# A change to a kernel

A Trainium2 kernel in raw Bass. Each change is traced through the code before it is run; then its result is given, and at the end why.

## The inputs

From the reference program:

~~~python
kernel_name = 'mk_xattn_ffn_d2_seqx_r4_0e161b'
~~~

The reference program's inputs, by name, type and shape:

~~~text
x: float32 [16, 128, 256]
ctx_1024: float32 [16, 128, 256]
mask_Bx1x1xS2_ik0: int32 [16, 1, 1, 128]
L0_xattn_Wq: float32 [256, 256]
L0_xattn_bq: float32 [256]
L0_xattn_Wk: float32 [256, 256]
L0_xattn_bk: float32 [256]
L0_xattn_Wv: float32 [256, 256]
L0_xattn_bv: float32 [256]
L0_xattn_gamma: float32 [256]
L0_xattn_beta: float32 [256]
L0_ffn_Wr: float32 [8, 256]
L0_ffn_br: float32 [8]
L0_ffn_Wl1: float32 [8, 256, 1024]
L0_ffn_bl1: float32 [8, 1024]
L0_ffn_Wl2: float32 [8, 512, 256]
L0_ffn_bl2: float32 [8, 256]
L0_ffn_biases_N: float32 [8]
L1_xattn_Wq: float32 [256, 1024]
L1_xattn_Wk: float32 [256, 1024]
L1_xattn_Wv: float32 [256, 1024]
L1_xattn_Wk_ip: float32 [256, 1024]
L1_xattn_Wv_ip: float32 [256, 1024]
L1_xattn_Wk_ap: float32 [256, 1024]
L1_xattn_Wv_ap: float32 [256, 1024]
L1_xattn_Wo: float32 [1024, 256]
L1_xattn_bo: float32 [256]
L1_xattn_rel_k: float32 [33, 64]
L1_xattn_rel_v: float32 [33, 64]
L1_xattn_alpha: float32 []
L1_xattn_beta: float32 []
L1_ffn_w1: float32 [1024, 256]
L1_ffn_conv_w: float32 [1024, 1, 3]
L1_ffn_conv_b: float32 [1024]
L1_ffn_w2: float32 [256, 1024]
~~~

## The kernel

This version passes the check below. Parts that the changes do not touch are left out, as marked.

~~~python
from contextlib import ExitStack
import numpy as np
import concourse.bass as bass
from concourse import mybir
F32 = mybir.dt.float32
BF16 = mybir.dt.bfloat16
I32 = mybir.dt.int32
U32 = mybir.dt.uint32
ALU = mybir.AluOpType
ACT = mybir.ActivationFunctionType
X = mybir.AxisListType.X
P = 128
NB = 16
D = 256
KD = D // P
NH = 16
DH0 = D // NH
STRIP = 32
HPT = P // STRIP
MT0 = NH // HPT
# ... lines 21 to 23 left out
EPS = 1e-5
TEXT, IMG = 77, 16
MAXREL = 16
NE = 8
TOPK = 2
HE = 512
KH = HE // P
ROWS_E = NB * P + P
N_TILES = (NB * P * TOPK + NE * (P - 1)) // P
class Link:
    def __init__(self, eng, sem, per):
        self.eng, self.sem, self.per, self.n, self.base = eng, sem, per, 0, 0
    def begin(self, b):
        self.base, self.n = b * self.per, 0
    def add(self, ins):
        ins.then_inc(self.sem, 1)
        self.n += 1
        assert self.n <= self.per, self.n
        return self.base + self.n
    def wait(self, count):
        apart(self.eng, self.sem, count)
# ... lines 45 to 48 left out
def since(eng, sem, count):
    if isinstance(count, int) and count <= 0:
        return
    eng.wait_ge(sem, count)
def apart(eng, sem, count):
    if not isinstance(count, int):
        count = eng.to_reg(count)
        eng.wait_ge(sem, 1)
    since(eng, sem, count)
# ... lines 58 to 82 left out
def layer0(nc, t, shared):
    with ExitStack() as ctx:
        early, used = shared["early"], [0]
        def sb(name, shape, dt=F32):
            n = int(np.prod(shape[1:]))
            if dt != F32 or used[0] + n > early.shape[1]:
                return ctx.enter_context(nc.sbuf_tensor(name, shape, dt))
            a = early[:, used[0]:used[0] + n]
            used[0] += n
            if len(shape) == 3:
                a = a.rearrange("p (a b) -> p a b", a=shape[1])
            if len(shape) == 4:
                a = a.rearrange("p (a b c) -> p a b c", a=shape[1], b=shape[2])
            return a
        def ps(name, shape, dt=F32):
            return ctx.enter_context(nc.psum_tensor(name, shape, dt))
        def sem(name):
            shared["semaphores"].append(nc.alloc_semaphore(name=name))
            return shared["semaphores"][-1]
# ... lines 102 to 105 left out
        ident, before, ones = cst("ident"), cst("before"), cst("ones")
        wq = sb("a_wq", [P, KD, MT0 * P])
        wk = sb("a_wk", [P, KD, MT0 * P])
        wv = sb("a_wv", [P, KD, D])
        wr = sb("a_wr", [P, KD, NE])
        bq = sb("a_bq", [P, MT0])
        bqs = sb("a_bqs", [P, MT0])
        bk = sb("a_bk", [P, MT0])
        bv = sb("a_bv", [P, D])
        gamma = sb("a_gamma", [P, D])
# ... lines 116 to 122 left out
        x_res = [sb(f"a_xr{p}", [P, D]) for p in range(2)]
        c_res = [sb(f"a_cr{p}", [P, D]) for p in range(2)]
        keep = [sb(f"a_keep{p}", [P, P]) for p in range(2)]
        stat = sb("a_stat", [P, 3, 6])
        agg = sb("a_agg", [P, 3, 2])
        rstd = sb("a_rstd", [P, 3, 2])
        xn = [sb(f"a_xn{p}", [P, D]) for p in range(2)]
# ... lines 130 to 143 stand in the diff
        score = sb("a_score", [P, NE])
        biased = sb("a_biased", [P, NE])
        best = sb("a_best", [P, 8])
        best_at = sb("a_best_at", [P, 8], U32)
# ... lines 148 to 171 left out
        S = [ps(f"a_S{j}", [P, MT0, P]) for j in range(HPT)]
        M = [ps(f"a_M{j}", [P, 512]) for j in range(2)]
        T = [ps(f"a_T{j}", [P, 512]) for j in range(2)]
        s_w = sem("a_weights")
        s_setup = sem("a_setup")
        s_bqs = sem("a_bqs")
# ... lines 178 to 184 stand in the diff
        s_pad = sem("a_pad")
        s_count = sem("a_count")
        l_norm, l_max, l_out, l_choose, l_list, l_fin = (sem("al_" + n) for n in "norm max out choose list final".split())
        l_norm2 = sem("al_norm2")
        l_pool = [sem(f"al_pool{k}") for k in range(3)]
        W = [(wq[:, :, :], t["L0_wqT"].rearrange("(k p) n -> p k n", p=P)),
# ... lines 191 to 194 left out
             (bv[:, :], t["L0_bv"].partition_broadcast(P)),
             (gamma[:, :], t["L0_gamma"].partition_broadcast(P)),
             (beta[:, :], t["L0_beta"].partition_broadcast(P)),
             (br[:, :], t["L0_br"].partition_broadcast(P)),
             (pick_bias[:, :], t["L0_pick_bias"].partition_broadcast(P)),
             (const[:, :], t["const"])]
        W_READY = 16 * len(W)
        def by_batch(steps):
            def run(eng):
                for b in range(4):
                    steps(b, b // 2, b % 2)
                with eng.Fori(2, NB // 2 - 2) as i:
# ... lines 207 to 211 left out
        def there(b):
            return not isinstance(b, int) or 0 <= b < NB
# ... lines 214 to 217 left out
        def _(sp):
            def store(b, p):
                sp.wait_ge(g["x1"], b + 1)
                sp.dma_start(rows_of(t["x1"], b), x1[p][:, :]).then_inc(s_x1out[p], 16)
# ... lines 222 to 229 left out
            def load_residual(b, p):
                since(sp, g["x1"], b - 1)
                sp.dma_start(x_res[p][:, :], rows_of(t["x"], b)).then_inc(s_res[p], 16)
# ... lines 233 to 249 left out
            for e in range(NE):
                n = sp.value_load(count_i[0:1, e:e + 1], min_val=0, max_val=NB * P)
                sp.dma_start(t["lists"][bass.ds(n + e * ROWS_E, P)], zeros[:, :]).then_inc(s_pad, 16)
# ... lines 253 to 256 left out
        def _(pool):
            nc.gpsimd.memset(zeros[:, :], 0.0).then_inc(s_setup, 1)
            nc.gpsimd.memset(shared["mhalf"][:, :], -0.5).then_inc(s_setup, 1)
            for p in range(2):
                nc.gpsimd.memset(va[p][:, :, :], 1.0).then_inc(s_setup, 1)
            pool.wait_ge(s_setup, 4)
            def inverse_std(link, eps, ready, done, b, k):
                apart(pool, ready, b + 1)
                link.begin(b)
                link(nc.gpsimd.tensor_scalar(rstd[:, k, 0:1], agg[:, k, 1:2], eps, None, ALU.add))
                nc.gpsimd.tensor_tensor(rstd[:, k, 1:2], rstd[:, k, 0:1], shared["mhalf"][:, :], ALU.pow).then_inc(done, 1)
            links = [Link(pool, l, 1) for l in l_pool]
            def std(n, b):
                eps, var, done = ((EPS, "var", "rstd"), (EPS0, "var1", "rstd1"), (EPS, "var2", "rstd2"))[n]
                inverse_std(links[n], eps, g[var], g[done], b, n)
            def residual(b, i, p):
                pool.wait_ge(s_res[p], 32 * (i + 1))
                nc.gpsimd.tensor_tensor(c_res[p][:, :], c_res[p][:, :], bv[:, :], ALU.add)
                nc.gpsimd.tensor_tensor(x_res[p][:, :], x_res[p][:, :], beta[:, :], ALU.add).then_inc(g["res"], 1)
            def scatter(b, p):
                apart(pool, g["slot"], b + 1)
                for k in range(TOPK):
                    nc.gpsimd.indirect_dma_start(t["lists"], bass.IndirectOffsetOnAxis(slot_i[p][:, k:k + 1], 0),
                                                 xn1[p][:, :], None).then_inc(s_sc[p], 16)
            for b in range(3):
                std(0, b)
# ... lines 283 to 292 stand in the diff
                    residual(b + 1, i + p, 1 - p)
                if there(b - 2):
                    scatter(b - 2, p)
# ... lines 296 to 299 left out
        def _(act):
# ... lines 301 to 304 left out
            nc.scalar.activation(bqs[:, :], bq[:, :], ACT.Copy, scale=SCALE0).then_inc(s_bqs, 1)
            act.wait_ge(s_bqs, 1)
            act.wait_ge(s_setup, 4)
            def project(b, p):
                act.wait_ge(g["t_mm"], b + 1)
                since(act, g["v_mm"], b - 1)
                nc.scalar.activation(tT[p][:, :, :], T[0][:, :].rearrange("p (c n) -> p c n", c=4), ACT.Copy).then_inc(g["t_sb"], 1)
            def queries(b, p):
                act.wait_ge(g["q_mm"], b + 1)
                since(act, g["s_mm"], b)
                for m in range(MT0):
                    ins = nc.scalar.activation(qT[:, m, :], M[0][:, m * P:(m + 1) * P], ACT.Identity,
                                               bias=bqs[:, m:m + 1], scale=SCALE0)
                ins.then_inc(g["q_sb"], 1)
            def values(b, p):
                act.wait_ge(g["v_mm"], b + 1)
                since(act, g["pv_mm"], 4 * (b - 1))
                nc.scalar.activation(va[p][:, :, 0:DH0], M[0][:, 0:D].rearrange("p (h d) -> p h d", h=NH), ACT.Copy)\
                    .then_inc(g["v_sb"], 1)
            def exps(b, p, h):
                act.wait_ge(g["s_sub"], 2 * b + h + 1)
                nc.scalar.activation(soft[p][h][:, :, :, :], soft[p][h][:, :, :, :], ACT.Exp).then_inc(g["s_exp"], 1)
            def probs(b, k):
                act.wait_ge(g["p_mm"], 4 * b + k + 1)
# ... lines 329 to 334 stand in the diff
                nc.scalar.activation(xn1T[:, :, :], T[1][:, 0:D].rearrange("p (c n) -> p c n", c=KD), ACT.Copy).then_inc(g["t1_sb"], 1)
            def exp_scores(b):
                act.wait_ge(g["score"], b + 1)
# ... lines 338 to 340 left out
            queries(0, 0)
            values(0, 0)
            project(1, 1)
# ... lines 344 to 349 stand in the diff
                    exp_scores(b - 2)
                if there(b + 1):
                    values(b + 1, 1 - p)
                if there(b + 2):
                    project(b + 2, p)
                if there(b):
                    for k in range(HPT):
                        probs(b, k)
                if there(b - 1):
                    next_rows(b - 1)
                if there(b + 1):
# ... lines 361 to 364 left out
        def _(pe):
            pe.wait_ge(s_w, W_READY)
            def transposes(b, i, p):
# ... lines 368 to 374 stand in the diff
                    ins = nc.tensor.transpose(T[0][:, (KD + c) * P:(KD + c + 1) * P], c_in[p][:, c * P:(c + 1) * P], ident)
                ins.then_inc(g["t_mm"], 1)
            def strips(out, w, src, done):
                for m in range(MT0):
# ... lines 379 to 382 left out
            def queries(b, p):
                pe.wait_ge(g["t_sb"], b + 1)
                since(pe, g["v_sb"], b)
# ... lines 386 to 392 stand in the diff
                for c in range(KD):
                    ins = nc.tensor.matmul(M[0][:, 0:D], tT[p][:, KD + c, :], wv[:, c, :], start=(c == 0), stop=(c == KD - 1))
                ins.then_inc(g["v_mm"], 1)
            def scores(b, p):
                pe.wait_ge(g["q_sb"], b + 1)
                pe.wait_ge(g["k_sb"], b + 1)
                since(pe, g["s_sub"], 2 * b)
                for m in range(MT0):
                    for j in range(HPT):
                        r = slice(j * STRIP, (j + 1) * STRIP)
                        ins = nc.tensor.matmul(S[j][:, m, :], qT[r, m, :], kT[r, m, :], start=True, stop=True)
                ins.then_inc(g["s_mm"], 1)
            def probabilities(b, p, k):
                pe.wait_ge(g["s_exp"], 2 * b + k // 2 + 1)
                bank = (T[0], M[0])[k % 2]
                if k > 1:
                    pe.wait_ge(g["p_sb"], 4 * b + k - 1)
                if k == 0 and there(b + 2):
                    pe.wait_ge(g["t_sb"], b + 3)
                if k == 1 and there(b + 1):
                    pe.wait_ge(g["v_sb"], b + 2)
                for m in range(MT0):
                    ins = nc.tensor.transpose(bank[:, m * P:(m + 1) * P], soft[p][k // 2][:, k % 2, m, :], ident)
                ins.then_inc(g["p_mm"], 1)
            def attend(b, p, k):
# ... lines 418 to 431 stand in the diff
                for c in range(KD):
                    ins = nc.tensor.transpose(T[1][:, c * P:(c + 1) * P], xn1[p][:, c * P:(c + 1) * P], ident)
                ins.then_inc(g["t1_mm"], 1)
            def router(b):
                pe.wait_ge(g["t1_sb"], b + 1)
                for c in range(KD):
                    ins = nc.tensor.matmul(T[1][:, D:D + NE], xn1T[:, c, :], wr[:, c, :], start=(c == 0), stop=(c == KD - 1))
                ins.then_inc(g["r_mm"], 1)
            def places(b):
                pe.wait_ge(g["chosen"], b + 1)
                nc.tensor.matmul(T[1][:, D + NE:D + 2 * NE], before, chosen[:, :], start=True, stop=True)
                nc.tensor.matmul(T[1][:, D + 2 * NE:D + 3 * NE], ones, chosen[:, :], start=True, stop=True)\
# ... lines 444 to 447 left out
            values(0, 0)
            transposes(1, 0, 1)
            scores(0, 0)
# ... lines 451 to 456 stand in the diff
                    transposes(b + 2, i + 1, p)
                if there(b + 1):
                    scores(b + 1, 1 - p)
                if there(b - 2):
                    places(b - 2)
                if there(b):
                    probabilities(b, p, 0)
                for k in range(HPT):
                    if k + 1 < HPT and there(b):
                        probabilities(b, p, k + 1)
                    if k == HPT - 1 and there(b - 1):
                        next_rows(b - 1, 1 - p)
                    if there(b):
                        attend(b, p, k)
                if there(b - 1):
# ... lines 472 to 474 left out
        def _(dve):
# ... lines 476 to 481 left out
            onehot, slots, weights = shared["onehot"], shared["slots"], shared["weights"]
# ... lines 483 to 488 left out
            def keep_mask(b, p):
                since(dve, g["k_sb"], b - 1)
                nc.vector.tensor_scalar(keep[p][:, :], mask_in[p][:, :], 0.0, cst("aug"), ALU.not_equal, ALU.not_equal)\
                    .then_inc(g["keep"], 1)
            def norm_var(done):
                norm.wait(done)
                nc.vector.bn_aggr(agg[:, 0, :], stat[:, 0, :]).then_inc(g["var"], 1)
            def norm_rows(b, p):
                dve.wait_ge(g["rstd"], b + 1)
                since(dve, g["t_mm"], b - 1)
                nc.vector.tensor_scalar(xn[p][:, :], x_in[p][:, :], agg[:, 0, 0:1], rstd[:, 0, 1:2], ALU.subtract, ALU.mult)\
                    .then_inc(g["xn"], 1)
# ... lines 501 to 504 left out
            def keys(b, p):
                dve.wait_ge(g["k_mm"], b + 1)
                since(dve, g["s_mm"], b)
                dve.wait_ge(g["keep"], b + 1)
                for m in range(MT0):
                    ins = nc.vector.scalar_tensor_tensor(kT[:, m, :], M[1][:, m * P:(m + 1) * P], bk[:, m:m + 1],
                                                         keep[p][:, :], ALU.add, ALU.mult)
                ins.then_inc(g["k_sb"], 1)
            def maxima(b):
                most.begin(b)
                dve.wait_ge(g["s_mm"], b + 1)
# ... lines 516 to 522 left out
            def less_max(b, p, h, done):
                most.wait(done[h])
                since(dve, g["p_mm"], 4 * (b - 1))
                for u in range(HPT // 2):
                    j = h * (HPT // 2) + u
# ... lines 528 to 545 stand in the diff
            def out_stats(done):
                out.wait(done)
                return out.add(nc.vector.bn_stats(stat[:, 1, :], attf))
            def out_var(done):
                apart(dve, l_out, done)
# ... lines 551 to 561 stand in the diff
                norm_2.begin(b)
                norm_2(nc.vector.bn_stats(stat[:, 2, :], x1[p][:, :]))
                nc.vector.bn_aggr(agg[:, 2, :], stat[:, 2, :]).then_inc(g["var2"], 1)
            def rows_normal(b, i, p):
                dve.wait_ge(g["rstd2"], b + 1)
                since(dve, s_sc[p], 32 * i)
                nc.vector.tensor_scalar(xn1[p][:, :], x1[p][:, :], agg[:, 2, 0:1], rstd[:, 2, 1:2], ALU.subtract, ALU.mult)\
                    .then_inc(g["xn1"], 1)
            def choose_score(b):
                pick.begin(b)
                dve.wait_ge(g["r_mm"], b + 1)
                since(dve, g["esc"], b)
                return pick.add(nc.vector.tensor_tensor(score[:, :], T[1][:, D:D + NE], br[:, :], ALU.add))
            def choose_biased(done):
                pick.wait(done)
                nc.vector.tensor_reduce(negmax[:, :], score[:, :], X, ALU.max, negate=True).then_inc(g["score"], 1)
                return pick.add(nc.vector.tensor_tensor(biased[:, :], score[:, :], pick_bias[:, :], ALU.add))
            def choose_best(done):
                pick.wait(done)
                return pick.add(nc.vector.max(best[:, :], biased[:, :]))
            def choose_index(done):
                pick.wait(done)
                return pick.add(nc.vector.max_index(best_at[:, :], best[:, :], biased[:, :]))
# ... lines 585 to 593 left out
            def list_counts(b):
                place.begin(b)
                dve.wait_ge(g["pos_mm"], b + 1)
                done = place.add(nc.vector.tensor_tensor(at_row[:, :], T[1][:, D + NE:D + 2 * NE], base[:, :], ALU.add))
                nc.vector.tensor_tensor(base[:, :], T[1][:, D + 2 * NE:D + 3 * NE], base[:, :], ALU.add).then_inc(g["prefix"], 1)
                return done
            def list_rows(b, done):
                place.wait(done)
                return place.add(nc.vector.tensor_tensor(picked_row[:, :, :], hot(b),
                                                         at_row[:, :].unsqueeze(1).to_broadcast([P, TOPK, NE]), ALU.mult))
            def list_sums(b, done):
                place.wait(done)
                row = slots[:, bass.ds(b, 1), :].rearrange("p o k -> p (o k)")
                return place.add(nc.vector.tensor_reduce(row, picked_row[:, :, :], X, ALU.add))
            def list_slots(b, i, p, done):
                since(dve, s_sc[p], 32 * i)
                place.wait(done)
                row = slots[:, bass.ds(b, 1), :].rearrange("p o k -> p (o k)")
                nc.vector.tensor_copy(slot_i[p][:, :], row).then_inc(g["slot"], 1)
# ... lines 613 to 615 left out
            keys(0, 0)
            done = maxima(0)
            for h in range(2):
                less_max(0, 0, h, done)
# ... lines 620 to 656 stand in the diff
                    less_max(b + 1, 1 - p, 0, most_done)
                if behind:
                    rows_normal(b - 1, i - 1 + p, 1 - p)
                if lists:
                    row = list_counts(b - 2)
# ... lines 662 to 676 stand in the diff
            chances = cmpt[:, 0:NB * TOPK, :]
            fin(nc.vector.tensor_tensor(chances.rearrange("p (b k) e -> p b k e", b=NB), onehot[:, :, :, :],
                                        escore[:, :, :].unsqueeze(2).to_broadcast([P, NB, TOPK, NE]), ALU.mult))
            fin(nc.vector.tensor_reduce(val[:, :, :].rearrange("p b k -> p (b k)"), chances, X, ALU.add))
            fin(nc.vector.tensor_tensor(tot[:, :], val[:, :, 0], val[:, :, 1], ALU.add))
            fin(nc.vector.reciprocal(rtot[:, :], tot[:, :]))
            fin(nc.vector.tensor_tensor(weights[:, :, :], val[:, :, :], rtot[:, :].unsqueeze(2).to_broadcast([P, NB, TOPK]), ALU.mult))
            dve.wait_ge(g["slot"], NB)
            dve.wait_ge(g["prefix"], NB)
            fin(nc.vector.tensor_tensor(count[:, :], base[:, :], cst("list"), ALU.subtract))
# ... lines 687 to 690 left out
            fin(nc.vector.tensor_tensor(cmp8[:, :, :], cst("upto").rearrange("p (a b) -> p a b", a=NE),
                                        ntile[:, :].unsqueeze(1).to_broadcast([P, NE, NE]), ALU.mult))
            fin(nc.vector.tensor_reduce(tile_end[:, :], cmp8[:, :, :], X, ALU.add))
            fin(nc.vector.tensor_tensor(tile_start[:, :], tile_end[:, :], ntile[:, :], ALU.subtract))
            fin(nc.vector.scalar_tensor_tensor(shift[:, :], tile_start[:, :], -float(P), cst("list"), ALU.mult, ALU.add))
# ... lines 696 to 713 left out
def experts(nc, t, shared):
    with ExitStack() as ctx:
        def sb(name, shape, dt=F32):
            return ctx.enter_context(nc.sbuf_tensor(name, shape, dt))
        def ps(name, shape, dt=F32):
            return ctx.enter_context(nc.psum_tensor(name, shape, dt))
        def sem(name):
            shared["semaphores"].append(nc.alloc_semaphore(name=name))
            return shared["semaphores"][-1]
        a, z = CONST_AT["ident"]
        ident = shared["const"][:, a:z]
        w1, w2, b1, b2 = (shared[n] for n in ("w1", "w2", "b1", "b2"))
        tile_expert, tile_row = shared["tile_expert"], shared["tile_row"]
        rows = [sb(f"b_rows{p}", [P, D]) for p in range(2)]
        rowsT = [sb(f"b_rowsT{p}", [P, KD, P]) for p in range(2)]
        gate = [sb(f"b_gate{p}", [P, HE]) for p in range(2)]
        up = [sb(f"b_up{p}", [P, HE]) for p in range(2)]
        hidT = [sb(f"b_hidT{p}", [P, KH, P]) for p in range(2)]
        out = [sb(f"b_out{p}", [P, D]) for p in range(2)]
        G = [ps(f"b_G{p}", [P, HE]) for p in range(2)]
        U = [ps(f"b_U{p}", [P, HE]) for p in range(2)]
# ... lines 735 to 740 stand in the diff
        g = {n: sem("b_" + n) for n in names.split()}
        def by_tile(steps):
            def run(eng):
                for n in range(4):
                    steps(n, n // 2, n % 2)
                with eng.Fori(2, (N_TILES - 3) // 2) as i:
# ... lines 747 to 751 left out
        def there(n):
            return not isinstance(n, int) or 0 <= n < N_TILES
        block = ctx.enter_context(nc.Block())
        @block.sync
        def _(sp):
            def load(n, p):
                at = tile_row[0:1, n:n + 1] if isinstance(n, int) else tile_row[0:1, bass.ds(n, 1)]
                row = sp.value_load(at, min_val=0, max_val=NE * ROWS_E - P)
                since(sp, g["rt_mm"], n - 1)
                sp.dma_start(rows[p][:, :], t["lists"][bass.ds(row, P)]).then_inc(s_in[p], 16)
# ... lines 762 to 764 left out
            def steps(n, i, p):
                load(n, p)
                if there(n - 3):
# ... lines 768 to 774 left out
        def _(pool):
            def steps(n, i, p):
                pool.wait_ge(g["silu"], n + 1)
                pool.wait_ge(g["up"], n + 1)
                nc.gpsimd.tensor_tensor(up[p][:, :], up[p][:, :], gate[p][:, :], ALU.mult).then_inc(g["hid"], 1)
            by_tile(steps)(pool)
        @block.scalar
        def _(act):
            def rows_sb(n, i, p):
                act.wait_ge(g["rt_mm"], n + 1)
                since(act, g["u_mm"], n - 1)
                nc.scalar.activation(rowsT[p][:, :, :], RT[:, :, :], ACT.Copy).then_inc(g["rt_sb"], 1)
# ... lines 787 to 792 stand in the diff
            rows_sb(1, 0, 1)
            def steps(n, i, p):
                if there(n + 2):
# ... lines 796 to 798 left out
                nc.scalar.activation(hidT[p][:, :, :], HT[:, :, :], ACT.Copy).then_inc(g["ht_sb"], 1)
                if there(n + 1):
                    activate(n + 1, 1 - p)
            by_tile(steps)(act)
        def expert_of(eng, n):
            at = tile_expert[0:1, n:n + 1] if isinstance(n, int) else tile_expert[0:1, bass.ds(n, 1)]
# ... lines 805 to 811 stand in the diff
                for c in range(KD):
                    ins = nc.tensor.transpose(RT[:, c, :], rows[p][:, c * P:(c + 1) * P], ident)
                ins.then_inc(g["rt_mm"], 1)
            def first_products(n, p, dst, at, free, done):
# ... lines 816 to 818 left out
                for c in range(KD):
                    w = w1[:, bass.ds(e, 1), c, at:at + HE].rearrange("p o n -> p (o n)")
# ... lines 821 to 824 left out
            def ups(n, p):
                first_products(n, p, U, HE, g["up"], g["u_mm"])
# ... lines 827 to 830 left out
            def steps(n, i, p):
                if there(n + 2):
                    transposes(n + 2, i + 1, p)
                if there(n + 1):
# ... lines 835 to 837 left out
                for k in range(KH):
                    ins = nc.tensor.transpose(HT[:, k, :], up[p][:, k * P:(k + 1) * P], ident)
                ins.then_inc(g["ht_mm"], 1)
                if there(n + 1):
# ... lines 842 to 845 left out
                for k in range(KH):
                    w = w2[:, bass.ds(e, 1), k, :].rearrange("p o n -> p (o n)")
                    ins = nc.tensor.matmul(Y[:, :], hidT[p][:, k, :], w, start=(k == 0), stop=(k == KH - 1))
                ins.then_inc(g["y_mm"], 1)
# ... lines 850 to 856 stand in the diff
                since(dve, g["hid"], n - 1)
                bias = b1[:, bass.ds(e, 1), :].rearrange("p o n -> p (o n)")
                nc.vector.tensor_tensor(gate[p][:, :], G[p][:, :], bias[:, 0:HE], ALU.add).then_inc(g["gate"], 1)
                dve.wait_ge(g["u_mm"], n + 1)
# ... lines 861 to 866 stand in the diff
                e = expert_of(dve, n)
                dve.wait_ge(g["y_mm"], n + 1)
                since(dve, s_out[p], 16 * i)
                nc.vector.tensor_tensor(out[p][:, :], Y[:, :], b2[:, bass.ds(e, 1), :].rearrange("p o n -> p (o n)"), ALU.add)\
# ... lines 871 to 873 left out
INNER = NH * DH1
MT1 = INNER // P
# ... lines 876 to 882 left out
L1_EARLY = ["Wq", "Wk0", "Wk1", "Wk2", "Wv0", "Wv1"]
HS = NH // 2
MS = MT1 // 2
# ... lines 886 to 889 left out
class Turns:
    def __init__(self):
        self.n, self.bank = 0, 0
    def begin(self, b, p):
        n = b * TURNS + TURNS_AHEAD - NO_BANDS
        if not isinstance(b, int) or b == NB - 2:
            self.n, self.bank = n, p
        else:
            assert b in (0, NB - 1) or (self.n == n and self.bank == p), (b, self.n, n)
    def next(self):
        n, k = self.n, self.bank
        self.n, self.bank = n + 1, 1 - k
        return n, k
def attention1(nc, t, shared):
    with ExitStack() as ctx:
        def sb(name, shape, dt=F32):
            return ctx.enter_context(nc.sbuf_tensor(name, shape, dt))
        def ps(name, shape, dt=F32):
            return ctx.enter_context(nc.psum_tensor(name, shape, dt))
        def sem(name):
            shared["semaphores"].append(nc.alloc_semaphore(name=name))
            return shared["semaphores"][-1]
        const = shared["const"]
        def cst(name):
            a, z = CONST_AT[name]
            return const[:, a:z]
# ... lines 916 to 922 stand in the diff
        relv = sb("c_relv", [2 * NREL, 2 * DH1])
        bo = sb("c_bo", [P, D])
        alphas = sb("c_alphas", [P, 2])
        tanhs = sb("c_tanhs", [P, 2])
        coef = sb("c_coef", [P, NS, NH])
# ... lines 928 to 937 left out
        agg = [sb(f"c_agg{p}", [P, 2]) for p in two]
        rstd = [sb(f"c_rstd{p}", [P, 2]) for p in two]
        xn = [sb(f"c_xn{p}", [P, D]) for p in two]
        xT = sb("c_xT", [P, KD, 2, P])
        cT = sb("c_cT", [P, KD, 2, P])
        qT = sb("c_qT", [P, MT1, 2, P])
        kT = sb("c_kT", [P, MT1, 2, P])
# ... lines 945 to 952 left out
        pT = [sb(f"c_pT{k}", [P, 4, P]) for k in two]
# ... lines 954 to 958 left out
        S = ps("c_S", [P, NH, P])
        T = [ps(f"c_T{k}", [P, 512]) for k in two]
# ... lines 961 to 978 left out
        l_front, l_sum, l_pool = (sem("cl_" + n) for n in "front sum pool".split())
# ... lines 980 to 983 left out
        def sheared(d, at, step, parts, width):
            part, head, _ = d.ap
# ... lines 986 to 1002 left out
        def _(sp):
            def load(b, p):
                sp.dma_start(c_in[p][:, :], rows_of(t["ctx"], b)).then_inc(s_in[p], 16)
                sp.dma_start(x_in[p][:, :], rows_of(t["x1"], b)).then_inc(s_in[p], 16)
# ... lines 1007 to 1028 left out
            sp.wait_ge(s_clear, 16 * 2 * NH)
            rel_in(0, 0, 0)
            def steps(b, i, p, first, last):
                if p == 0 and not last_pair(i):
                    if first:
                        sp.wait_ge(g["xn"], 2)
# ... lines 1035 to 1048 left out
        def _(pool):
# ... lines 1050 to 1058 left out
            def inverse_std(b, p):
# ... lines 1060 to 1062 left out
                nc.gpsimd.tensor_tensor(rstd[p][:, 1:2], rstd[p][:, 0:1], shared["mhalf"][:, :], ALU.pow).then_inc(g["rstd"], 1)
# ... lines 1064 to 1101 left out
        def _(act):
            for name in ("Wv2", "Wo"):
                act.dma_start(weights[name], t["L1_" + name].rearrange("(k p) n -> p k n", p=P)).then_inc(s_late, 16)
# ... lines 1105 to 1107 left out
            def empty(dst, view, **kw):
                n, k = turns.next()
                act.wait_ge(g["filled"], n + 1)
                nc.scalar.activation(dst, view(T[k]), ACT.Copy, **kw).then_inc(g["emptied"], 1)
# ... lines 1112 to 1137 left out
            def exps(b, p, h):
                act.wait_ge(g["s_sub"], 2 * b + h + 1)
                hs = slice(h * HS, (h + 1) * HS)
                nc.scalar.activation(soft[p][:, hs, :], soft[p][:, hs, :], ACT.Exp).then_inc(g["s_exp"], 1)
# ... lines 1142 to 1144 left out
            def attended(b):
                for h in two:
                    act.wait_ge(g["o_mm"], 2 * b + h + 1)
                    nc.scalar.activation(attT[:, h * MS:(h + 1) * MS, :], O[h][:, :, :], ACT.Copy).then_inc(g["o_sb"], 1)
# ... lines 1149 to 1188 left out
        def _(pe):
            pe.wait_ge(shared["s_layer1"], 16 * len(L1_EARLY))
# ... lines 1191 to 1208 left out
            def rows(i):
                pe.wait_ge(g["xn"], 2 * i + 2)
# ... lines 1211 to 1242 left out
            def scores(b, p):
                for h in two:
# ... lines 1245 to 1250 left out
                    ins.then_inc(g["s_mm"], 1)
            def attend(b, p):
# ... lines 1253 to 1255 left out
                def weighted(k, n):
# ... lines 1257 to 1259 left out
                    for j in range(4):
                        head = 4 * k + j
# ... lines 1262 to 1265 left out
                    ins.then_inc(g["pv_mm"], 1)
# ... lines 1267 to 1328 left out
        def _(dve):
            dve.wait_ge(s_setup, 1)
            nc.vector.memset(coef[:, 0, :], 1.0).then_inc(s_alpha, 1)
            for s in range(1, NS):
                nc.vector.tensor_scalar(coef[:, s, :], tanhs[:, s - 1:s].to_broadcast([P, NH]), 1.0, None, ALU.add).then_inc(s_alpha, 1)
            dve.wait_ge(s_alpha, NS)
            front = Link(dve, l_front, 2)
# ... lines 1336 to 1341 left out
            def rows(b, i, p):
# ... lines 1343 to 1353 left out
                nc.vector.bn_aggr(agg[p][:, :], stat[p][:, :]).then_inc(g["var"], 1)
            def rows_normal(b, p):
                dve.wait_ge(g["rstd"], b + 1)
                nc.vector.tensor_scalar(xn[p][:, :], x2[p][:, :], agg[p][:, 0:1], rstd[p][:, 1:2], ALU.subtract, ALU.mult)\
                    .then_inc(g["xn"], 1)
# ... lines 1359 to 1362 left out
            def less_max(b, i, p, h):
# ... lines 1364 to 1369 left out
                dve.wait_ge(g["s_mm"], 2 * b + h + 1)
# ... lines 1371 to 1383 left out
                ins.then_inc(g["s_sub"], 1)
            def shares(b, p, h):
                hs = slice(h * HS, (h + 1) * HS)
                sum_l.begin(2 * b + h)
                dve.wait_ge(g["s_exp"], 2 * b + h + 1)
# ... lines 1389 to 1393 left out
                nc.vector.tensor_tensor(share[:, :, hs], share[:, :, hs], coef[:, :, hs], ALU.mult).then_inc(g["share"], 1)
# ... lines 1395 to 1431 left out
MH = HID // P
# ... lines 1433 to 1436 left out
def feed_forward(nc, t, shared, out):
    with ExitStack() as ctx:
        def sb(name, shape, dt=F32):
            return ctx.enter_context(nc.sbuf_tensor(name, shape, dt))
        def ps(name, shape, dt=F32):
            return ctx.enter_context(nc.psum_tensor(name, shape, dt))
        def sem(name):
            shared["semaphores"].append(nc.alloc_semaphore(name=name))
            return shared["semaphores"][-1]
# ... lines 1446 to 1449 left out
        ident, ones = cst("ident"), cst("ones")
# ... lines 1451 to 1453 left out
        w1, w2 = wi[0][:, :].rearrange("p (k n) -> p k n", k=KD), wi[1][:, :].rearrange("p (k n) -> p k n", k=MH)
# ... lines 1455 to 1462 left out
        agg = sb("d_agg", [P, 2])
        rstd = sb("d_rstd", [P, 2])
        xn = sb("d_xn", [P, D])
# ... lines 1466 to 1471 left out
        row = [sb(f"d_row{k}", [P, P]) for k in two]
# ... lines 1473 to 1487 left out
        l_w, l_front, l_conv, l_q = (sem("dl_" + n) for n in "weights front conv quant".split())
# ... lines 1489 to 1529 left out
        def _(pool):
# ... lines 1531 to 1533 left out
            nc.gpsimd.tensor_copy(ident_b[:, :], ident).then_inc(s_id, 1)
            lk = Link(pool, l_pool, 1)
            def inverse_std(b):
# ... lines 1537 to 1539 left out
                nc.gpsimd.tensor_tensor(rstd[:, 1:2], rstd[:, 0:1], shared["mhalf"][:, :], ALU.pow).then_inc(g["rstd"], 1)
            by_batch(lambda b, *_: inverse_std(b))(pool)
        @block.scalar
        def _(act):
# ... lines 1544 to 1546 left out
            def front(b):
                act.wait_ge(g["xt_mm"], b + 1)
                since(act, g["h_mm"], b)
                nc.scalar.activation(xiT[:, :, :], XT[:, :, :], ACT.Copy).then_inc(g["xt_sb"], 1)
                act.wait_ge(g["row_mm"], b + 1)
                since(act, g["h"], b)
                nc.scalar.activation(row[0][:, :], B[:, 0:P], ACT.Copy).then_inc(g["row_sb"], 1)
# ... lines 1554 to 1564 left out
            def second(b):
                act.wait_ge(g["row2_mm"], b + 1)
                since(act, g["gi"], b)
                nc.scalar.activation(row[1][:, :], B[:, P:2 * P], ACT.Copy).then_inc(g["row2_sb"], 1)
# ... lines 1569 to 1579 left out
        def _(pe):
# ... lines 1581 to 1584 left out
            def front(b, i, p):
# ... lines 1586 to 1618 left out
        def _(dve):
# ... lines 1620 to 1632 left out
            def front(b, i, p):
# ... lines 1634 to 1636 left out
                nc.vector.bn_aggr(agg[:, :], stat[:, :]).then_inc(g["var"], 1)
                dve.wait_ge(g["rstd"], b + 1)
# ... lines 1639 to 1648 left out
                nc.vector.tensor_scalar(diag[0][:, :], ident, unit[:, 0:1], wunit[:, 0:1], ALU.mult, ALU.mult).then_inc(g["xi"], 1)
# ... lines 1650 to 1667 left out
            def quantise(b, i, p):
# ... lines 1669 to 1675 left out
                nc.vector.tensor_scalar(diag[1][:, :], ident, peak[:, 3:4], None, ALU.mult).then_inc(g["diag2"], 1)
# ... lines 1677 to 1692 left out
            def steps(b, i, p, first, last):
# ... lines 1694 to 1698 left out
                if not (isinstance(b, int) and b + 2 >= NB):
                    front(b + 2, i + 1, p)
# ... lines 1701 to 1708 left out
def build(nc, t, out, phases="ABC"):
    with ExitStack() as ctx:
        def sb(name, shape, dt=F32):
            return ctx.enter_context(nc.sbuf_tensor(name, shape, dt))
        shared = {
# ... lines 1714 to 1717 left out
            "weights": sb("weights", [P, NB, TOPK]),
            "tile_rows": sb("tile_rows", [P, NB, TOPK], I32),
            "tile_expert": sb("tile_expert", [P, N_TILES], I32),
            "tile_row": sb("tile_row", [P, N_TILES], I32),
# ... lines 1722 to 1728 stand in the diff
        for n, name in enumerate(L1_EARLY):
            weights[name] = shared["early"][:, n * size:(n + 1) * size].rearrange("p (k n) -> p k n", n=INNER)
        def load_layer1(eng):
# ... lines 1732 to 1748 stand in the diff
            layer0(nc, t, shared)
            release_semaphores(nc, shared)
            experts(nc, t, shared)
        layer1(nc, t, shared, out)
def strip_columns(w):
    a = np.zeros((w.shape[1], NH, STRIP), w.dtype)
    a[:, :, :DH0] = w.T.reshape(w.shape[1], NH, DH0)
    return a.reshape(w.shape[1], NH * STRIP)
def strip_bias(b, mask_row):
    a = np.zeros((NH, STRIP), b.dtype)
    a[:, :DH0] = b.reshape(NH, DH0)
    a[:, DH0] = mask_row
    return np.ascontiguousarray(a.reshape(MT0, P).T)
def pair_blocks(a):
    r, c = a.shape
# ... lines 1764 to 1803 left out
~~~

## The check

Each version is built for the chip and then run in the instruction-level simulator with its race detector on. The run must end, and the outputs must be finite and agree with the reference within bounds. A version can fail by a data race, a semaphore race, a deadlock, NaN or inf, wrong values, a read of memory that it has not written, or a refusal by the build. The simulator fills memory that was never written with NaN and refuses most reads of bytes that still belong to an earlier tile.

## Change 1, to the kernel above

~~~diff
--- before.py
+++ after.py
@@ -130,14 +130,14 @@
         tT = [sb(f"a_tT{p}", [P, 4, P]) for p in range(2)]
         qT = sb("a_qT", [P, MT0, P])
         kT = sb("a_kT", [P, MT0, P])
-        va = [sb(f"a_va{p}", [P, NH, DH0 + 1]) for p in range(2)]
+        va = [sb(f"a_va{p}", [P, NH, STRIP]) for p in range(2)]
         soft = [[sb(f"a_soft{p}{h}", [P, HPT // 2, MT0, P]) for h in range(2)] for p in range(2)]
         top = sb("a_top", [P, HPT, MT0])
         pT = [sb(f"a_pT{k}", [P, MT0, P]) for k in range(2)]
+        oT = sb("a_oT", [P, MT0, P])
         den = sb("a_den", [P, NH])
         att = sb("a_att", [P, NH, DH0])
         attf = att[:, :, :].rearrange("p h d -> p (h d)")
-        y = sb("a_y", [P, D])
         x1 = [sb(f"a_x1{p}", [P, D]) for p in range(2)]
         xn1 = [sb(f"a_xn1{p}", [P, D]) for p in range(2)]
         xn1T = sb("a_xn1T", [P, KD, P])
@@ -178,7 +178,7 @@
         s_in = [sem(f"a_in{p}") for p in range(2)]
         s_res = [sem(f"a_res{p}") for p in range(2)]
         s_x1out = [sem(f"a_x1out{p}") for p in range(2)]
-        names = ("keep var rstd xn t_mm t_sb q_mm q_sb k_mm k_sb v_mm v_sb s_mm s_sub s_exp p_mm p_sb pv_mm att var1 rstd1 "
+        names = ("keep var rstd xn t_mm t_sb q_mm q_sb k_mm k_sb v_mm v_sb s_mm s_sub s_exp p_mm p_sb pv_mm ot_sb ot_mm att var1 rstd1 "
                  "x1 var2 rstd2 xn1 t1_mm t1_sb r_mm score esc pos_mm chosen prefix slot res")
         g = {n: sem("a_" + n) for n in names.split()}
         s_sc = [sem(f"a_scatter{p}") for p in range(2)]
@@ -283,10 +283,10 @@
             pool.wait_ge(s_w, W_READY)
             residual(0, 0, 0)
             def steps(b, i, p):
+                if there(b + 3):
+                    std(0, b + 3)
                 if there(b - 1):
                     std(1, b - 1)
-                if there(b + 3):
-                    std(0, b + 3)
                 if there(b - 1):
                     std(2, b - 1)
                 if there(b + 1):
@@ -329,6 +329,10 @@
                 since(act, g["pv_mm"], 4 * b + k - 1)
                 nc.scalar.activation(pT[k % 2][:, :, :], (T[0], M[0])[k % 2][:, :].rearrange("p (h n) -> p h n", h=MT0), ACT.Copy)\
                     .then_inc(g["p_sb"], 1)
+            def attended(b):
+                act.wait_ge(g["pv_mm"], 4 * b + 4)
+                since(act, g["ot_mm"], b)
+                nc.scalar.activation(oT[:, :, :], M[1][:, :].rearrange("p (m n) -> p m n", m=MT0), ACT.Copy).then_inc(g["ot_sb"], 1)
             def next_rows(b):
                 act.wait_ge(g["t1_mm"], b + 1)
                 since(act, g["r_mm"], b)
@@ -344,6 +348,8 @@
             for h in range(2):
                 exps(0, 0, h)
             def steps(b, i, p):
+                if there(b - 1):
+                    attended(b - 1)
                 if there(b + 1):
                     queries(b + 1, 1 - p)
                 if there(b - 2):
@@ -368,7 +374,7 @@
                 pe.wait_ge(g["xn"], b + 1)
                 pe.wait_ge(s_in[p], 48 * (i + 1))
                 since(pe, g["t_sb"], b)
-                since(pe, g["p_sb"], 4 * b - 9)
+                since(pe, g["att"], b - 2)
                 for c in range(KD):
                     nc.tensor.transpose(T[0][:, c * P:(c + 1) * P], xn[p][:, c * P:(c + 1) * P], ident)
                 for c in range(KD):
@@ -386,7 +392,7 @@
                 since(pe, g["p_sb"], 4 * (b - 1))
                 strips(M[0], wq, [tT[p][:, c, :] for c in range(KD)], g["q_mm"])
             def keys(b, p):
-                since(pe, g["att"], b - 1)
+                since(pe, g["ot_sb"], b - 1)
                 strips(M[1], wk, [tT[p][:, KD + c, :] for c in range(KD)], g["k_mm"])
             def values(b, p):
                 pe.wait_ge(g["q_sb"], b + 1)
@@ -418,14 +424,20 @@
                 pe.wait_ge(g["p_sb"], 4 * b + k + 1)
                 if k == 0:
                     pe.wait_ge(g["v_sb"], b + 1)
-                    since(pe, g["att"], b)
+                    since(pe, g["ot_sb"], b)
                     if there(b + 1):
                         pe.wait_ge(g["k_sb"], b + 2)
                 for m in range(MT0):
                     head = m * HPT + k
-                    ins = nc.tensor.matmul(M[1][:, head * (DH0 + 1):(head + 1) * (DH0 + 1)], pT[k % 2][:, m, :],
-                                           va[p][:, head, :], start=True, stop=True)
+                    ins = nc.tensor.matmul(M[1][k * STRIP:(k + 1) * STRIP, m * P:(m + 1) * P], va[p][:, head, :],
+                                           pT[k % 2][:, m, :], start=True, stop=True, tile_position=(0, k * STRIP))
                 ins.then_inc(g["pv_mm"], 1)
+            def attention(b):
+                pe.wait_ge(g["ot_sb"], b + 1)
+                pe.wait_ge(g["p_sb"], 4 * b + 3)
+                for m in range(MT0):
+                    ins = nc.tensor.transpose(T[0][:, m * P:(m + 1) * P], oT[:, m, :], ident)
+                ins.then_inc(g["ot_mm"], 1)
             def next_rows(b, p):
                 pe.wait_ge(g["xn1"], b + 1)
                 since(pe, g["prefix"], b)
@@ -451,6 +463,9 @@
             def steps(b, i, p):
                 if there(b + 1):
                     queries(b + 1, 1 - p)
+                if there(b - 1):
+                    attention(b - 1)
+                if there(b + 1):
                     keys(b + 1, 1 - p)
                     values(b + 1, 1 - p)
                 if there(b + 2):
@@ -528,18 +543,16 @@
                     ins = nc.vector.tensor_tensor(soft[p][h][:, u, :, :], S[j][:, :, :],
                                                   top[:, j, :].unsqueeze(2).to_broadcast([P, MT0, P]), ALU.subtract)
                 ins.then_inc(g["s_sub"], 1)
-            o = M[1][:, 0:NH * (DH0 + 1)].rearrange("p (h d) -> p h d", h=NH)
+            o = T[0][:, :].rearrange("p (h d) -> p h d", h=NH)
             def denominators(b):
                 out.begin(b)
-                dve.wait_ge(g["pv_mm"], 4 * b + 4)
+                dve.wait_ge(g["ot_mm"], b + 1)
                 return out.add(nc.vector.reciprocal(den[:, :], o[:, :, DH0]))
             def attention_out(done):
                 out.wait(done)
                 nc.vector.tensor_tensor(att[:, :, :], o[:, :, 0:DH0], den[:, :].unsqueeze(2).to_broadcast([P, NH, DH0]), ALU.mult)\
                     .then_inc(g["att"], 1)
             def out_rows(b, p):
-                out.begin(b)
-                out.n = 1
                 dve.wait_ge(g["res"], b + 1)
                 dve.wait_ge(g["att"], b + 1)
                 return out.add(nc.vector.tensor_tensor(attf, attf, c_res[p][:, :], ALU.add))
@@ -551,11 +564,11 @@
                 nc.vector.bn_aggr(agg[:, 1, :], stat[:, 1, :]).then_inc(g["var1"], 1)
             def rows_scaled(b):
                 dve.wait_ge(g["rstd1"], b + 1)
-                return out.add(nc.vector.scalar_tensor_tensor(y[:, :], attf, agg[:, 1, 0:1], gamma[:, :], ALU.subtract, ALU.mult))
+                return out.add(nc.vector.scalar_tensor_tensor(attf, attf, agg[:, 1, 0:1], gamma[:, :], ALU.subtract, ALU.mult))
             def rows_out(b, i, p, done):
                 since(dve, s_x1out[p], 16 * i)
                 out.wait(done)
-                nc.vector.scalar_tensor_tensor(x1[p][:, :], y[:, :], rstd[:, 1, 1:2], x_res[p][:, :], ALU.mult, ALU.add)\
+                nc.vector.scalar_tensor_tensor(x1[p][:, :], attf, rstd[:, 1, 1:2], x_res[p][:, :], ALU.mult, ALU.add)\
                     .then_inc(g["x1"], 1)
             def rows_stats(b, p):
                 dve.wait_ge(g["x1"], b + 1)
@@ -620,37 +633,30 @@
             norm_in(2, 1, 0)
             def steps(b, i, p):
                 front, ahead, behind, lists = there(b + 3), there(b + 1), there(b - 1), there(b - 2)
-                if behind:
-                    rows = out_rows(b - 1, 1 - p)
                 if lists:
                     best = choose_score(b - 2)
-                if behind:
-                    rows = out_stats(rows)
-                if lists:
-                    best = choose_biased(best)
-                if behind:
-                    out_var(rows)
-                if lists:
-                    best = choose_best(best)
                 if front:
                     stats = norm_stats(b + 3, i + 1 + p, 1 - p)
                 if lists:
-                    best = choose_index(best)
+                    best = choose_biased(best)
                 if front:
                     norm_var(stats)
                 if lists:
+                    best = choose_index(choose_best(best))
                     choose(b - 2, choose_hot(b - 2, best))
+                if behind:
+                    attention_out(denominators(b - 1))
+                    out_var(out_stats(out_rows(b - 1, 1 - p)))
                 if ahead:
                     keys(b + 1, 1 - p)
+                if front:
+                    norm_rows(b + 3, 1 - p)
                 if behind:
                     rows = rows_scaled(b - 1)
                 if front:
-                    norm_rows(b + 3, 1 - p)
+                    keep_mask(b + 3, 1 - p)
                 if behind:
                     rows_out(b - 1, i - 1 + p, 1 - p, rows)
-                if front:
-                    keep_mask(b + 3, 1 - p)
-                if behind:
                     rows_stats(b - 1, 1 - p)
                 if ahead:
                     most_done = maxima(b + 1)
@@ -662,15 +668,7 @@
                 if ahead:
                     less_max(b + 1, 1 - p, 1, most_done)
                 if lists:
-                    row = list_rows(b - 2, row)
-                if there(b):
-                    dens = denominators(b)
-                if lists:
-                    row = list_sums(b - 2, row)
-                if there(b):
-                    attention_out(dens)
-                if lists:
-                    list_slots(b - 2, i - 1, p, row)
+                    list_slots(b - 2, i - 1, p, list_sums(b - 2, list_rows(b - 2, row)))
             by_batch(steps)(dve)
             dve.wait_ge(g["esc"], NB)
             dve.wait_ge(g["chosen"], NB)
@@ -735,6 +733,7 @@
         RT = ps("b_RT", [P, KD, P])
         HT = ps("b_HT", [P, KH, P])
         Y = ps("b_Y", [P, D])
+        s_b2 = sem("b_bias")
         s_in = [sem(f"b_in{p}") for p in range(2)]
         s_out = [sem(f"b_out_{p}") for p in range(2)]
         names = "rt_mm rt_sb g_mm u_mm gate silu up hid ht_mm ht_sb y_mm y_sb"
@@ -787,6 +786,7 @@
             def activate(n, p):
                 act.wait_ge(g["gate"], n + 1)
                 nc.scalar.activation(gate[p][:, :], gate[p][:, :], ACT.Silu).then_inc(g["silu"], 1)
+            act.dma_start(b2, t["L0_bl2"].partition_broadcast(P)).then_inc(s_b2, 16)
             shared["load_layer1"](act)
             rows_sb(0, 0, 0)
             activate(0, 0)
@@ -805,7 +805,7 @@
             return eng.value_load(at, min_val=0, max_val=NE - 1)
         @block.tensor
         def _(pe):
-            pe.wait_ge(shared["s_experts"], 16 * 4)
+            pe.wait_ge(shared["s_experts"], 16 * 3)
             def transposes(n, i, p):
                 pe.wait_ge(s_in[p], 16 * (i + 1))
                 since(pe, g["rt_sb"], n)
@@ -850,7 +850,7 @@
             by_tile(steps)(pe)
         @block.vector
         def _(dve):
-            dve.wait_ge(shared["s_experts"], 16 * 4)
+            dve.wait_ge(shared["s_experts"], 16 * 3)
             def hidden(n, i, p):
                 e = expert_of(dve, n)
                 dve.wait_ge(g["g_mm"], n + 1)
@@ -861,6 +861,7 @@
                 since(dve, g["ht_mm"], n - 1)
                 nc.vector.tensor_tensor(up[p][:, :], U[p][:, :], bias[:, HE:2 * HE], ALU.add).then_inc(g["up"], 1)
             hidden(0, 0, 0)
+            dve.wait_ge(s_b2, 16)
             def steps(n, i, p):
                 if there(n + 1):
                     hidden(n + 1, i + p, 1 - p)
@@ -916,7 +917,8 @@
         ident = cst("ident")
         weights = dict(shared["layer1"])
         weights["Wv2"] = sb("c_wv2", [P, KD, INNER])[:, :, :]
-        weights["Wo"] = sb("c_wo", [P, MT1, D])[:, :, :]
+        weights["Wo"] = shared["b2"]
+        assert NE == MT1
         wq, wo = weights["Wq"], weights["Wo"]
         wk, wv = ([weights[f"W{n}{s}"] for s in range(NS)] for n in "kv")
         relk = sb("c_relk", [P, 2 * NREL])
@@ -1722,7 +1724,7 @@
             "semaphores": [],
             "s_experts": ctx.enter_context(nc.semaphore("s_experts")),
             "s_layer1": ctx.enter_context(nc.semaphore("s_layer1")),
-            "early": sb("early", [P, len(L1_EARLY) * KD * INNER]),
+            "early": sb("early", [P, len(L1_EARLY) * KD * INNER + NE * D]),
         }
         size = KD * INNER
         shared["layer1"] = weights = {}
@@ -1732,17 +1734,17 @@
             for name, dst in weights.items():
                 eng.dma_start(dst, t["L1_" + name].rearrange("(k p) n -> p k n", p=P)).then_inc(shared["s_layer1"], 16)
         shared["load_layer1"] = load_layer1
+        shared["b2"] = shared["early"][:, len(L1_EARLY) * size:].rearrange("p (e d) -> p e d", e=NE)
         t["lists"] = nc.dram_tensor("expert_lists", (NE * ROWS_E, D), F32, kind="Internal").ap()
         t["expert_out"] = nc.dram_tensor("expert_out", (N_TILES * P, D), F32, kind="Internal").ap()
         t["x1"] = nc.dram_tensor("rows_after_attention", (NB, P, D), F32, kind="Internal").ap()
         t["x3"] = nc.dram_tensor("rows_after_attention_1", (NB, P, D), F32, kind="Internal").ap()
         with ExitStack() as moe:
-            for name, shape in (("w1", [P, NE, KD, 2 * HE]), ("w2", [P, NE, KH, D]), ("b1", [P, NE, 2 * HE]), ("b2", [P, NE, D])):
+            for name, shape in (("w1", [P, NE, KD, 2 * HE]), ("w2", [P, NE, KH, D]), ("b1", [P, NE, 2 * HE])):
                 shared[name] = moe.enter_context(nc.sbuf_tensor("moe_" + name, shape, F32))
             def load_experts(eng):
                 s = shared["s_experts"]
                 eng.dma_start(shared["b1"][:, :, :], t["L0_bl1"].partition_broadcast(P)).then_inc(s, 16)
-                eng.dma_start(shared["b2"][:, :, :], t["L0_bl2"].partition_broadcast(P)).then_inc(s, 16)
                 eng.dma_start(shared["w1"][:, :, :, :], t["L0_Wl1"].rearrange("e (k p) n -> p e k n", p=P)).then_inc(s, 16)
                 eng.dma_start(shared["w2"][:, :, :, :], t["L0_Wl2"].rearrange("e (k p) n -> p e k n", p=P)).then_inc(s, 16)
             shared["load_experts"] = load_experts
~~~

### Trace

1. The diff in order.
- `va` widens to [P,16,32]. `oT` [P,4,128] is new. `y` goes. Semaphores `ot_sb` and `ot_mm` are new.
- Pool: `std(0,b+3)` moves before `std(1,b-1)`.
- ACT: `attended` copies M[1] to `oT` at the start of a step.
- PE: `transposes` waits on `att`; `keys` and `attend` wait on `ot_sb`; `attend` writes M[1] by 32-partition strips; `attention` transposes `oT` into T[0].
- DVE: `o` is now a view of T[0]; the step is reordered; `attf` is updated in place.
- Experts: `b2` moves into `early`, loaded by ACT with `s_b2`; the `s_experts` waits drop to 48.
- Layer 1: `Wo` takes the `b2` bytes. `early` grows by NE*D.

2. Layout. For strip k and m, head = 4m+k. The matmul gives `va[:, head, :]`.T @ `pT[:, m, :]`, a [32,128] block at partitions 32k, columns 128m. The stationary operand has 32 columns and K is 128, so tile (0, 32k) matches the output's start partition, as the Trainium skill's TensorE page asks. Transposing `oT[:, m, :]` puts head 4m+k, dimension d at column 128m+32k+d = 32*head+d, which is what `o` reads. Column DH0 holds the sum against ones. All 128x512 elements of M[1] are written before ACT copies them, and `va` is filled whole by `memset(va[p][:, :, :], 1.0)`, so no byte is unwritten.

3. Does `start=True` in four strips spoil a sum? Each matmul is a complete group, and the skill's PSUM page says the clear touches bits, not data. Nothing is lost.

4. M[1] order, step b=5. PE `keys(6)` waits `ot_sb` >= 5, which is `attended(4)` complete. `attend(5, k=0)` waits `ot_sb` >= 5 and `k_sb` >= 7, so DVE has finished reading the keys of batch 6. ACT `attended(5)` waits `pv_mm` >= 24. For `oT`, `attended(5)` waits `ot_mm` >= 5, so `attention(4)` has read it. M[1] and `oT` are ordered.

5. T[0] order, middle step b=5. `attention(4)` waits `p_sb` >= 19, which covers the k=2 copy of batch 4 out of T[0]; the k=0 copy is earlier. `transposes(7)` then waits `att` >= 5, which is `attention_out(4)`, the final DVE read of T[0]. `probabilities(5,0)` waits `t_sb` >= 8, after those transposes. In the middle of the loop the bank is handed over properly. At step 0 there is no earlier `o`, and `transposes(2)` needs only `t_sb` >= 2.

6. Cycles? In step 5 DVE runs `choose_score(3)`, the statistics of batch 8, then `denominators(4)`, which needs `ot_mm` >= 5. PE issues `attention(4)` after `queries(6)`, and ACT does `attended(4)` before its own `queries(6)`. DVE `keys(6)` needs `k_mm` >= 7, issued by PE after `attention(4)`. `transposes(7)` needs `att` >= 5, posted before DVE `keys(6)`, and `xn` >= 8 from the previous step. Pool serves `var` of batch 8 before `var1` of batch 4, matching the DVE order. `list_counts(3)` needs `places(3)`, which PE issues after `scores(6)`. No cycle appears.

7. Links. Adds per batch on `out` are the reciprocal, `out_rows`, `out_stats` and `rows_scaled`: four, as before, since the removed `out.n = 1` stood for the reciprocal. In-place `attf` is waited for by `out.wait(done)` in `rows_out`. The next `attention_out` overwrites it after DVE's own wait for `x1` in `rows_stats`, which `rows_out`, the batch's last reader, posts.

8. The tail of T[0]. `probabilities` guards T[0] with `if k == 0 and there(b + 2): pe.wait_ge(g["t_sb"], b + 3)`, and the `att` wait lives only in `transposes`, called under `there(b + 2)`. What holds PE when b+2 is out of range?
 At b=14, `transposes(16)` is absent. PE still runs `scores(15)`, waiting `k_sb` >= 16. DVE `keys(15)` follows `attention_out(13)` in step 14, and VectorE is a strict FIFO, so that read is over before `probabilities(14,0)` writes. This trip closes.

9. At b=15, PE issues no `queries`, `keys`, `values`, `transposes` or `scores`. Its list is `attention(14)` into T[0] with `ot_mm` = 15, then `places(13)`, then `probabilities(15,0)` into T[0].
 - `places(13)` waits `chosen` >= 14. DVE posts that through `choose(13, ...)`, which stands before `attention_out(denominators(14))` in step 15.
 - `probabilities(15,0)` waits `s_exp` >= 31. That comes from `exps(15,0)`, fed by `less_max(15,0)` in DVE step 14, also before the reads in question.
 - The `t_sb` wait is skipped because `there(17)` is false, and k=0 skips the `p_sb` wait.

10. Could another wait imply `att` >= 15? `ot_sb` >= 15 inside `attention(14)` concerns only ACT's copy. `next_rows(14)` waits `xn1` >= 15, which would imply it, but it stands at k=3, after the T[0] write. `attend(15,0)` also follows. Thus `denominators(14)` and `attention_out(14)` read T[0] with nothing between them and PE's transposes of batch 15 into the same bank and all quadrants. The printed iteration bounds leave this trip: the dynamic loop stops before i=6, batch 12, so 15 is a tail step with an integer b. The omitted tail lines are not printed, but batch 15 must be processed.

11. `attention(15)` in step 16 is safe, because `next_rows(14)` has by then waited for `xn1` >= 15. The fault is confined to batch 14's result.

12. Experts. `b2` occupies `early` past the six L1 weights, so `load_layer1` does not overlap it. ACT loads it in the experts' block; DVE waits `s_b2` >= 16 before its first `b2` read, and `hidden(0,0,0)` reads only `b1`. Three loads remain on `s_experts`, matching 48. `Wo` is [P,8,256], equal in shape to `b2`, and is loaded in the layer 1 phase. Space: `early` gains 8 KiB, the moe `b2` gives 8 KiB back, and `va` plus `oT` less `y` adds about 3 KiB, some of it possibly within the wider `early`; layer 1 trades its own `Wo` for the same 8 KiB. Growth is small.

13. Forecast. No build refusal or cycle shows. The one fault is the PE write of `probabilities(15,0)` against DVE's read of batch 14's output in T[0]. It is unordered on every schedule, and PE has only two small matmuls between `attention(14)` and the write. The race detector should report it before values are compared.

Verdict before the run: it fails with a data race (chance of passing: 6 in 100).

### Result

The version failed with a data race.

~~~text
PsumBankConflict: PSUM bank conflict (core 0): DVE READ(a_T0) and the earlier PE WRITE(a_T0) both use PSUM bank 6, partitions 0-31, and nothing orders them: the earlier instruction is PE instruction #1236 and engine DVE is only synchronized with PE instructions through #1230.
Prior Instruction I-2163 :  PE Matmult out=[dt.float32@a_T0_set+384:[[512, 128], [1, 128]]] in=[dt.float32@const_set:[[674, 128], [1, 128]], dt.float32@early_set+11978:[[14336, 128], [1, 128]]] start_tensor_calc=True stop_tensor_calc=True is_transpose=True tile_size=(128, 128) tile_position=(0, 0)  update:S[a_p_mm]++1
Current Instruction I-3065 : DVE Reciprocal wait:S[a_ot_mm]>=15 out=[dt.float32@early_set+14170:[[14336, 128], [1, 16]]] in=[dt.float32@a_T0_set+16:[[512, 128], [32, 16]]]  update:S[al_out]++1
~~~

## Trying a fix

Steps 9 and 10 found this fault. PE's transpose #1236, at `a_T0_set+384` with `a_p_mm`, is `probabilities(15, 0)`; DVE's `Reciprocal`, waiting `a_ot_mm` >= 15, is `denominators(14)`, synchronized through #1230. The repair must wait for `att` where `transposes(b + 2)` is absent.

~~~diff
--- before.py
+++ after.py
@@ -416,4 +416,6 @@
                 if k == 0 and there(b + 2):
                     pe.wait_ge(g["t_sb"], b + 3)
+                if k == 0 and not there(b + 2):
+                    pe.wait_ge(g["att"], b)
                 if k == 1 and there(b + 1):
                     pe.wait_ge(g["v_sb"], b + 2)
~~~

For batch 15 PE now waits `att` >= 15, posted by `attention_out(14)` after both DVE reads of T[0]. DVE needs only `ot_mm` >= 15, which PE posts earlier, and its preceding `choose(13, ...)` already serves `places(13)`, so no cycle arises. Batch 14 gains a harmless wait for 14. No memory or added increment is involved. The remaining risk is a second fault hidden by the first, perhaps in the moved `b2` and `Wo` or in left-out lines. Chance of passing: 88 in 100.

The patched version passed the check.

The run confirms that the wait closes the race and hides no second fault that the check sees; the patched version was not run on a chip. The patch cures it and keeps the whole change. It gives up only the overlap of batch 15's first transposes with DVE's reads of batch 14. At b=14 the wait adds no order, as step 8 shows. The forecast's point on `places(13)` rests on the left-out end of `choose`.

## Why change 1 failed

A write over a PSUM bank that another engine reads must be ordered after that read, by a wait on the reader's semaphore or through a chain of other waits. `att` reports the end of DVE's reads of T[0], and in the failing version PE waited for it only in `transposes`; at b=15 no other wait before the write implied it. Before the change `o` lay in M[1], and `since(pe, g["att"], b)` in `attend` guarded it in every trip.

A chip could be harmed too (not run): DVE may read batch 15's transposes as batch 14's output, and the Trainium skill's PSUM page says a TensorE write and a VectorE access in one bank and quadrant at once raise `PSUM_COLLISION` and can return wrong data.

The trace in hindsight. The forecast before the run was right. Steps 8 to 10 decided it: step 8 asked what holds PE once `transposes` is out of range, step 9 listed PE's work at b=15, and step 10 showed that `ot_sb` covers only ACT's copy and that the `xn1` wait comes after the T[0] write. The instruction numbers agree with step 13's two matmuls between. Steps 9 and 10 rest partly on left-out lines, the tail of `by_batch` and the end of `choose` that likely posts `chosen`; the `a_ot_mm` >= 15 in the message settles that the trip with b=15 runs. The patched version keeps the rest of the change, so its pass also supports what the trace says on cycles, links, space and `b2`.

To carry over. When a result moves to a PSUM bank that another step reuses, check that the reader's completion is waited for, directly or through a chain of other waits, before the next write of that bank, above all in the last trips, where a guard such as `there(b + 2)` removes the call that held the wait.
